# A change to a kernel

A Trainium2 kernel in Tile for eight cores. Each change is traced through the code before it is run; then its result is given, and at the end why.

## The inputs

From the reference program:

~~~python
kernel_name = 'mk_decoder_preln_d1_seqx_r4_e5970c'
~~~

The reference program's inputs, by name, type and shape, before any split over the cores:

~~~text
x: bfloat16 [4, 512, 512]
ctx_1024: bfloat16 [4, 512, 256]
L0_attn_Wqkv: bfloat16 [512, 6144]
L0_attn_Wz: bfloat16 [512, 2048]
L0_attn_Wb: bfloat16 [512, 16]
L0_attn_Wa: bfloat16 [512, 16]
L0_attn_conv_w: bfloat16 [6144, 1, 4]
L0_attn_A_log: bfloat16 [16]
L0_attn_dt_bias: bfloat16 [16]
L0_attn_norm_w: bfloat16 [128]
L0_attn_Wout: bfloat16 [2048, 512]
L0_xattn_Wq: bfloat16 [128, 256]
L0_xattn_bq: bfloat16 [128]
L0_xattn_Wk: bfloat16 [128, 256]
L0_xattn_bk: bfloat16 [128]
L0_ffn_A: bfloat16 [8, 64, 512]
L0_ffn_Bw: bfloat16 [8, 512, 64]
L0_ffn_Wg: bfloat16 [8, 512]
~~~

## The kernel

This version passes the check below.

~~~python
import numpy as np
import concourse.bass as bass
import concourse.tile as tile
from concourse import mybir
BF = mybir.dt.bfloat16
F32 = mybir.dt.float32
ACT = mybir.ActivationFunctionType
ALU = mybir.AluOpType
AX = mybir.AxisListType
NH = 8
NC = 4
NG = 4
P = 128
EPS6 = 1e-6
BATCH = ("core_a", "core_b")
LEVELS = [2, 4, 8, 16, 32, 64]
def input_shard_spec():
    return {
        "x": (BATCH, None, None),
        "ctx_1024": (BATCH, None, None),
        "L0_attn_Wz": (None, "hbm"),
        "L0_attn_Wb": (None, "hbm"),
        "L0_attn_Wa": (None, "hbm"),
        "L0_attn_A_log": ("hbm",),
        "L0_attn_dt_bias": ("hbm",),
        "L0_attn_Wout": ("hbm", None),
    }
def _consts():
    i = np.arange(P)
    ident = np.eye(P, dtype=np.float32)
    swap = np.zeros((P, P), np.float32)
    swap[i, (i + 64) % P] = 1.0
    upper = (i[:, None] <= i[None, :]).astype(np.float32)
    slower = (i[:, None] > i[None, :]).astype(np.float32)
    neg = np.where(i[:, None] <= i[None, :], 0.0, -30000.0).astype(np.float32)
    base = np.concatenate([ident, upper, slower, neg], axis=1)
    perm = np.stack([ident, swap])
    lm = []
    for s in [1] + LEVELS:
        bi = i[:, None] // s
        bt = i[None, :] // s
        lm.append(((bt % 2 == 1) & (bi == bt - 1)).astype(np.float32))
    ie = []
    for s in LEVELS:
        cols = i[(i // s) % 2 == 0]
        ie.append(ident[:, cols])
    return base, perm, np.concatenate(lm, axis=1), np.concatenate(ie, axis=1)
def kernel(tc: tile.TileContext, ins: dict, outs: list) -> None:
    nc = tc.nc
    ins = {k: v[tuple(slice(None) for _ in v.shape)] for k, v in ins.items()}
    x = ins["x"]
    ctx = ins["ctx_1024"]
    wqkv = ins["L0_attn_Wqkv"]
    out = outs[0][:, :, :]
    GROUPS = [list(range(8))]
    base_np, perm_np, lm_np, ie_np = _consts()
    import ml_dtypes
    bf = ml_dtypes.bfloat16
    base_d = nc.inline_tensor(base_np.astype(bf), name="c_base")
    perm_d = nc.inline_tensor(perm_np.astype(bf), name="c_perm")
    lm_d = nc.inline_tensor(lm_np.astype(bf), name="c_lm")
    ie_d = nc.inline_tensor(ie_np.astype(bf), name="c_ie")
    pid_s = nc.sync.partition_id()
    half_s = nc.sync.snap(pid_s % 2)
    pid_v = nc.vector.partition_id()
    partner_v = nc.vector.snap(((pid_v + 1) % 2) + (pid_v // 2) * 2)
    pools = []
    def pool(name, bufs, **kw):
        p = tc.tile_pool(name=name, bufs=bufs, **kw)
        r = p.__enter__()
        pools.append(p)
        return r
    cp = pool("const", 1)
    wp = pool("wts", 1)
    wk = pool("work", 2)
    sm = pool("small", 2)
    ps = pool("psum", 1, space=bass.MemoryType.PSUM)
    def psbig():
        return ps.tile([P, 512], F32, name="big", tag="big", bufs=3)
    def psinv():
        return ps.tile([P, 512], F32, name="inv", tag="inv", bufs=3)
    def pschain():
        return ps.tile([P, 512], F32, name="chain", tag="chain", bufs=2)
    def pstr():
        return ps.tile([P, 1024], BF, name="trp", tag="big", bufs=3)[:, 0:512]
    xt = cp.tile([P, NC, 512], BF, name="xt", tag="t4", bufs=3)
    xv = x[0].rearrange("(c p) d -> p c d", p=P)
    nc.sync.dma_start(out=xt[:, 0:2], in_=xv[:, 0:2])
    base = cp.tile([P, 4 * P], BF, name="base")
    nc.scalar.dma_start(out=base[:], in_=base_d[:, :])
    nc.sync.dma_start(out=xt[:, 2:4], in_=xv[:, 2:4])
    ident = base[:, 0:P]
    upper = base[:, P:2 * P]
    slower = base[:, 2 * P:3 * P]
    neg = base[:, 3 * P:4 * P]
    xwq = wk.tile([P, 2, 256], BF, name="xwq", tag="raw", bufs=8)
    nc.gpsimd.dma_start(out=xwq[:, 0, :], in_=ins["L0_xattn_Wq"])
    nc.gpsimd.dma_start(out=xwq[:, 1, :], in_=ins["L0_xattn_Wk"])
    ctxt = cp.tile([P, 4, 256], BF, name="ctxt", tag="t4", bufs=3)
    nc.gpsimd.dma_start(out=ctxt[:], in_=ctx[0].rearrange("(n p) c -> p n c", p=P))
    hp = cp.tile([P, 2, 8], BF, name="hp")
    nc.scalar.dma_start(out=hp[:, 0, :], in_=ins["L0_attn_A_log"].unsqueeze(0).broadcast_to([P, 8]))
    nc.scalar.dma_start(out=hp[:, 1, :], in_=ins["L0_attn_dt_bias"].unsqueeze(0).broadcast_to([P, 8]))
    wab = cp.tile([P, 4, 16], BF, name="wab")
    nc.scalar.dma_start(out=wab[:, :, 0:8], in_=ins["L0_attn_Wb"].rearrange("(k p) h -> p k h", p=P))
    nc.scalar.dma_start(out=wab[:, :, 8:16], in_=ins["L0_attn_Wa"].rearrange("(k p) h -> p k h", p=P))
    xb = cp.tile([P, 2], BF, name="xb")
    nc.scalar.dma_start(out=xb[:, 0:1], in_=ins["L0_xattn_bq"].unsqueeze(1))
    nc.scalar.dma_start(out=xb[:, 1:2], in_=ins["L0_xattn_bk"].unsqueeze(1))
    cw = wk.tile([24, P, 4], BF, name="cw", tag="raw", bufs=8)
    convw = ins["L0_attn_conv_w"].rearrange("(g e h p) o k -> g e h p (o k)", g=3, e=2, p=P)
    w3 = wqkv.rearrange("(k p) (g e c) -> p k g e c", p=P, g=3, e=2)
    wts = []
    def load_w(g):
        wt = wp.tile([P, 3, 4, 256], BF, name="wt", bufs=4)
        wts.append(wt)
        for q in (1, 2, 0):
            nc.sync.dma_start(
                out=wt[:, q],
                in_=w3[:, :, q, bass.ds(half_s, 1), g * 256:(g + 1) * 256].rearrange("p k e c -> p k (e c)"),
            )
            if g == 0:
                nc.sync.dma_start(
                    out=cw[q * 8:(q + 1) * 8],
                    in_=convw[q, bass.ds(half_s, 1)].rearrange("e h p k -> (e h) p k"),
                )
    load_w(0)
    lm = cp.tile([P, 7, P], BF, name="lm")
    nc.sync.dma_start(out=lm[:], in_=lm_d[:, :].rearrange("p (l f) -> p l f", l=7))
    ie = cp.tile([P, 6, 64], BF, name="ie")
    nc.sync.dma_start(out=ie[:], in_=ie_d[:, :].rearrange("p (l f) -> p l f", l=6))
    load_w(1)
    wz = cp.tile([P, 4, 1024], BF, name="wz", tag="b8", bufs=3)
    wzv = ins["L0_attn_Wz"].rearrange("(k p) c -> p k c", p=P)
    nc.sync.dma_start(out=wz[:, :, 0:512], in_=wzv[:, :, 0:512])
    perm = cp.tile([P, P], BF, name="perm")
    nc.sync.dma_start(out=perm[:], in_=perm_d[bass.ds(half_s, 1)].rearrange("e p f -> (e p) f"))
    load_w(2)
    load_w(3)
    nc.sync.dma_start(out=wz[:, :, 512:1024], in_=wzv[:, :, 512:1024])
    wo = cp.tile([P, NH, 512], BF, name="wo")
    nc.sync.dma_start(out=wo[:], in_=ins["L0_attn_Wout"].rearrange("(h p) d -> p h d", p=P))
    nw = cp.tile([P, 1], BF, name="nw")
    nc.sync.dma_start(out=nw[:], in_=ins["L0_attn_norm_w"].unsqueeze(1))
    wg = cp.tile([8, 512], BF, name="wg")
    nc.sync.dma_start(out=wg[:], in_=ins["L0_ffn_Wg"])
    xm = cp.tile([P, 2, 512], BF, name="xm")
    xh = x[0].rearrange("(r j e p) d -> r j p e d", r=2, j=2, e=2)
    for r in range(2):
        for j in range(2):
            nc.sync.dma_start(
                out=xm[j * 64:(j + 1) * 64, r],
                in_=xh[r, j, :, bass.ds(half_s, 1), :].rearrange("p e d -> p (e d)"),
            )
    fst = cp.tile([P, 2, 4, 512], BF, name="fst", tag="rx", bufs=2)
    fa = fst[:, 0]
    fb = fst[:, 1].rearrange("p m (e r) -> p m e r", e=8)
    nc.sync.dma_start(out=fa, in_=ins["L0_ffn_A"].rearrange("e r d -> (e r) d").rearrange("(m p) d -> p m d", p=P))
    for m in range(4):
        nc.sync.dma_start(out=fb[:, m], in_=ins["L0_ffn_Bw"][:, m * P:(m + 1) * P, :].rearrange("e o r -> o e r"))
    ones = cp.tile([P, P], BF, name="ones")
    nc.vector.memset(ones[:], 1.0)
    half_c = cp.tile([P, 8], F32, name="half_c")
    nc.vector.memset(half_c[:, 0:4], -0.5)
    nc.vector.memset(half_c[:, 4:8], 0.5)
    zt = [cp.tile([P, NC, P], BF, name="zt%d" % l) for l in range(6)]
    lo = [cp.tile([P, NC, P], BF, name="lo%d" % l) for l in range(6)]
    def presets():
        for l in range(6):
            nc.vector.memset(lo[l][:], 0.0)
            nc.vector.tensor_copy(out=zt[l][:], in_=ident.unsqueeze(1).broadcast_to([P, NC, P]))
    def layernorm(src, dst):
        st = sm.tile([P, 6], F32, name="lnst")
        mv = sm.tile([P, 2], F32, name="lnmv")
        rs = sm.tile([P, 1], F32, name="lnrs")
        nc.vector.bn_stats(out=st[:], in_=src)
        nc.vector.bn_aggr(out=mv[:], in_=st[:])
        nc.vector.tensor_scalar(out=rs[:], in0=mv[:, 1:2], scalar1=1e-5, scalar2=None, op0=ALU.add)
        nc.gpsimd.tensor_tensor(out=rs[:], in0=rs[:], in1=half_c[:, 0:1], op=ALU.pow)
        nc.vector.tensor_scalar(out=dst, in0=src, scalar1=mv[:, 0:1], scalar2=rs[:], op0=ALU.subtract, op1=ALU.mult)
    z0 = cp.tile([P, 1], F32, name="z0")
    eA = cp.tile([P, 8], F32, name="eA")
    nc.scalar.activation(out=eA[:], in_=hp[:, 0], func=ACT.Exp)
    warm = cp.tile([P, 8], F32, name="warm")
    nc.scalar.activation(out=warm[:], in_=eA[:], func=ACT.Softplus)
    xnT = cp.tile([P, 4, 512], BF, name="xnT")
    xn = cp.tile([P, NC, 512], BF, name="xn", tag="t4", bufs=3)
    lst = sm.tile([P, NC, 6], F32, name="lst", bufs=1)
    lmv = sm.tile([P, NC, 2], F32, name="lmv", bufs=1)
    lrs = sm.tile([P, NC], F32, name="lrs", bufs=1)
    for b in range(2):
        for c in (2 * b, 2 * b + 1):
            nc.vector.bn_stats(out=lst[:, c], in_=xt[:, c])
            nc.vector.bn_aggr(out=lmv[:, c], in_=lst[:, c])
        nc.vector.tensor_scalar(out=lrs[:, 2 * b:2 * b + 2], in0=lmv[:, 2 * b:2 * b + 2, 1], scalar1=1e-5, scalar2=None, op0=ALU.add)
        nc.gpsimd.tensor_tensor(out=lrs[:, 2 * b:2 * b + 2], in0=lrs[:, 2 * b:2 * b + 2], in1=half_c[:, 0:2], op=ALU.pow)
        for c in (2 * b, 2 * b + 1):
            nc.vector.tensor_scalar(out=xn[:, c], in0=xt[:, c], scalar1=lmv[:, c, 0:1], scalar2=lrs[:, c:c + 1], op0=ALU.subtract, op1=ALU.mult)
    for k in range(4):
        t = pstr()
        for c in range(NC):
            nc.tensor.transpose(t[:, c * P:(c + 1) * P], xn[:, c, k * P:(k + 1) * P], ident)
        if k % 2:
            nc.scalar.copy(out=xnT[:, k], in_=t[:])
        else:
            nc.vector.tensor_copy(out=xnT[:, k], in_=t[:])
    ctxT = [wk.tile([P, 512], BF, name="ctxT", tag="raw", bufs=8) for _ in range(2)]
    for cc in range(2):
        t = ps.tile([P, 1024], BF, name="trx", tag="chain", bufs=2)[:, 0:512]
        for n in range(4):
            nc.tensor.transpose(t[:, n * P:(n + 1) * P], ctxt[:, n, cc * P:(cc + 1) * P], ident)
        nc.scalar.copy(out=ctxT[cc][:], in_=t[:])
    xwT = wk.tile([P, 2, 2, P], BF, name="xwT", tag="raw", bufs=8)
    t = ps.tile([P, 1024], BF, name="trx", tag="chain", bufs=2)[:, 0:512]
    for w in range(2):
        for cc in range(2):
            nc.tensor.transpose(t[:, (w * 2 + cc) * P:(w * 2 + cc + 1) * P], xwq[:, w, cc * P:(cc + 1) * P], ident)
    nc.scalar.copy(out=xwT[:].rearrange("p a b f -> p (a b f)"), in_=t[:])
    xqk = cp.tile([P, 2, 512], BF, name="xqk", tag="t4", bufs=3)
    xbf = cp.tile([P, 2], F32, name="xbf")
    nc.vector.tensor_copy(out=xbf[:], in_=xb[:])
    for w in range(2):
        pp = pschain()
        for cc in range(2):
            nc.tensor.matmul(pp[:], lhsT=xwT[:, w, cc], rhs=ctxT[cc][:], start=(cc == 0), stop=(cc == 1))
        nc.scalar.activation(out=xqk[:, w], in_=pp[:], func=ACT.Identity, bias=xbf[:, w:w + 1])
    gp = psbig()
    for c in range(NC):
        for k in range(4):
            nc.tensor.matmul(gp[:, c * 16:(c + 1) * 16], lhsT=xnT[:, k, c * P:(c + 1) * P], rhs=wab[:, k], start=(k == 0), stop=(k == 3))
    gp3 = gp[:, 0:64].rearrange("p (c h) -> p c h", c=NC)
    sarg = cp.tile([P, NC, 16], F32, name="sarg")
    nc.vector.tensor_scalar(out=sarg[:, :, 0:8], in0=gp3[:, :, 0:8], scalar1=-1.0, scalar2=None, op0=ALU.mult)
    nc.vector.tensor_tensor(out=sarg[:, :, 8:16], in0=gp3[:, :, 8:16], in1=hp[:, 1].unsqueeze(1).broadcast_to([P, NC, 8]), op=ALU.add)
    sp = cp.tile([P, NC, 16], F32, name="sp")
    nc.scalar.activation(out=sp[:], in_=sarg[:], func=ACT.Softplus)
    beta = cp.tile([P, NH, NC], F32, name="beta")
    nc.scalar.activation(out=beta[:], in_=sp[:, :, 0:8].rearrange("p c h -> p h c"), func=ACT.Exp, scale=-1.0)
    nc.vector.tensor_scalar(out=z0[:], in0=beta[:, 0, 0:1], scalar1=2.0, scalar2=None, op0=ALU.is_gt)
    gneg = cp.tile([P, NH, NC], F32, name="gneg")
    nc.vector.tensor_tensor(out=gneg[:], in0=sp[:, :, 8:16].rearrange("p c h -> p h c"), in1=eA[:].unsqueeze(2).broadcast_to([P, NH, NC]), op=ALU.mult)
    gb = cp.tile([P, 32], BF, name="gb")
    nc.vector.tensor_scalar(out=gb[:], in0=gneg[:].rearrange("p h c -> p (h c)"), scalar1=-1.0, scalar2=None, op0=ALU.mult)
    gcol = psbig()
    nc.tensor.matmul(gcol[:, 0:32], lhsT=upper, rhs=gb[:], start=True, stop=True)
    nc.tensor.matmul(gcol[:, 32:64], lhsT=ones[:], rhs=gb[:], start=True, stop=True)
    nc.tensor.matmul(gcol[:, 64:96], lhsT=slower, rhs=gb[:], start=True, stop=True)
    gex = cp.tile([P, 96], F32, name="gex")
    nc.scalar.activation(out=gex[:], in_=gcol[:, 0:96], func=ACT.Exp)
    ngam = cp.tile([P, 32], F32, name="ngam")
    nc.vector.tensor_scalar(out=ngam[:], in0=gex[:, 0:32], scalar1=-1.0, scalar2=None, op0=ALU.mult)
    gC = gex[:, 32:64]
    eC = gex[:, 64:96]
    ET = cp.tile([P, NH, NC, P], BF, name="ET", tag="b8", bufs=3)
    GB = cp.tile([P, NH, NC, P], BF, name="GB", tag="b8", bufs=3)
    zb = cp.tile([P, 1], F32, name="zb")
    def decay(h):
        bt = wk.tile([P, NC, P], BF, name="bt", tag="raw", bufs=8)
        nc.vector.tensor_tensor(
            out=bt[:], in0=upper.unsqueeze(1).broadcast_to([P, NC, P]),
            in1=gb[:, h * 4:(h + 1) * 4].unsqueeze(2).broadcast_to([P, NC, P]), op=ALU.mult)
        btf = bt[:].rearrange("p c t -> p (c t)")
        e1 = psinv()
        nc.tensor.matmul(e1[:], lhsT=slower, rhs=btf, start=True, stop=False)
        nc.tensor.matmul(e1[:], lhsT=ident, rhs=neg.unsqueeze(1).broadcast_to([P, NC, P]), start=False, stop=True)
        nc.scalar.activation(out=ET[:, h].rearrange("p c t -> p (c t)"), in_=e1[:], func=ACT.Exp)
        e2 = psinv()
        nc.tensor.matmul(e2[:], lhsT=ones[:], rhs=btf, start=True, stop=True)
        nc.scalar.activation(out=GB[:, h].rearrange("p c t -> p (c t)"), in_=e2[:], func=ACT.Exp)
        if h == NH - 1:
            nc.vector.tensor_scalar(out=zb[:], in0=GB[:, h, 0, 0:1], scalar1=2.0, scalar2=None, op0=ALU.is_gt)
    attT = cp.tile([P, 4, 512], BF, name="attT")
    def softmax_part():
        att = cp.tile([P, 4, 512], BF, name="att", tag="t4", bufs=3)
        for m in range(4):
            pp = pschain()
            nc.tensor.matmul(pp[:], lhsT=xqk[:, 0, m * P:(m + 1) * P], rhs=xqk[:, 1], start=True, stop=True)
            mx = sm.tile([P, 1], F32, name="xmx")
            nc.vector.reduce_max(out=mx[:], in_=pp[:], axis=AX.X)
            nc.vector.tensor_scalar(out=mx[:], in0=mx[:], scalar1=-1.0, scalar2=z0[:], op0=ALU.mult, op1=ALU.add)
            ssum = sm.tile([P, 1], F32, name="xsum")
            ee = wk.tile([P, 512], BF, name="xee", tag="raw", bufs=8)
            nc.scalar.activation(out=ee[:], in_=pp[:], func=ACT.Exp, bias=mx[:], accum_out=ssum[:])
            rr = sm.tile([P, 1], F32, name="xrr")
            nc.vector.reciprocal(out=rr[:], in_=ssum[:])
            nc.vector.tensor_scalar(out=att[:, m], in0=ee[:], scalar1=rr[:], scalar2=None, op0=ALU.mult)
            yield 1.5
        for n in range(4):
            t = ps.tile([P, 1024], BF, name="trx", tag="chain", bufs=2)[:, 0:512]
            for m in range(4):
                nc.tensor.transpose(t[:, m * P:(m + 1) * P], att[:, m, n * P:(n + 1) * P], ident)
            nc.vector.tensor_copy(out=attT[:, n], in_=t[:])
            yield 3.0
    cwc = cp.tile([P, 24, 4], BF, name="cwc")
    def conv_cols():
        t = pstr()
        for k in range(4):
            nc.tensor.transpose(t[:, k * 24:(k + 1) * 24], cw[:, :, k], ident[0:24, 0:24])
        nc.vector.tensor_copy(out=cwc[:], in_=t[:, 0:96].rearrange("p (k t) -> p t k", k=4))
    def diags(g):
        dg = wp.tile([P, 3, 2, 4, P], BF, name="dg%d" % g)
        dgs[g] = dg
        for q in (1, 2, 0):
            for hh in range(2):
                ti = q * 8 + 2 * g + hh
                nc.gpsimd.tensor_tensor(
                    out=dg[:, q, hh], in0=ident.unsqueeze(1).broadcast_to([P, 4, P]),
                    in1=cwc[:, ti].unsqueeze(2).broadcast_to([P, 4, P]), op=ALU.mult)
                yield 1.2
    def ffn_weights():
        faT = cp.tile([P, 4, 512], BF, name="faT", tag="t4", bufs=3)
        fbT = cp.tile([P, 4, 512], BF, name="fbT", tag="t4", bufs=3)
        ffw.extend([faT, fbT])
        for k in range(4):
            t = pstr()
            for m in range(4):
                nc.tensor.transpose(t[:, m * P:(m + 1) * P], fa[:, m, k * P:(k + 1) * P], ident)
            nc.vector.tensor_copy(out=faT[:, k], in_=t[:])
            yield 3.0
        for k in range(4):
            t = pstr()
            for m in range(4):
                nc.tensor.transpose(t[:, m * P:(m + 1) * P], fb[:, m, 2 * k:2 * k + 2].rearrange("p e r -> p (e r)"), ident)
            nc.vector.tensor_copy(out=fbT[:, k], in_=t[:])
            yield 3.0
        wgT = cp.tile([P, 4, 8], BF, name="wgT")
        t = pstr()
        for k in range(4):
            nc.tensor.transpose(t[:, k * 8:(k + 1) * 8], wg[:, k * P:(k + 1) * P], ident[0:8, 0:8])
        nc.vector.tensor_copy(out=wgT[:].rearrange("p a b -> p (a b)"), in_=t[:, 0:32])
        ffw.append(wgT)
        yield 0.0
    KT, VS, KD, ATt, QG, TT, UU, MM, LTs, nsbs = {}, {}, {}, {}, {}, {}, {}, {}, {}, {}
    ZS = [cp.tile([P, 2, NH, P], BF, name="ZS%d" % i) for i in range(2)]
    oT = [cp.tile([P, NH, 2, 2, 64], BF, name="oT%d" % i) for i in range(2)]
    bcols, ermss = {}, {}
    tails = cp.tile([P, 4, 3, 2, 3], BF, name="tails")
    def project(u, q):
        r, g = u
        pp = psbig()
        for hh in range(2):
            for k in range(4):
                nc.tensor.matmul(pp[:, hh * 256:(hh + 1) * 256], lhsT=wts[g][:, q, k, hh * P:(hh + 1) * P], rhs=xnT[:, k, r * 256:(r + 1) * 256], start=(k == 0), stop=(k == 3))
        raw = wk.tile([P, 2, 260], BF, name="raw%d" % q, tag="raw", bufs=8)
        pv = pp[:].rearrange("p (h t) -> p h t", h=2)
        nc.scalar.copy(out=raw[:, :, 3:259], in_=pv)
        if r == 0:
            nc.vector.tensor_scalar(out=raw[:, :, 0:3], in0=pv[:, :, 0:3], scalar1=0.0, scalar2=None, op0=ALU.mult)
            nc.vector.tensor_copy(out=tails[:, g, q], in_=pv[:, :, 253:256])
        else:
            nc.vector.scalar_tensor_tensor(out=raw[:, :, 0:3], in0=pv[:, :, 0:3], scalar=0.0, in1=tails[:, g, q], op0=ALU.mult, op1=ALU.add)
        return raw
    def conv(u, q, raw, dst):
        pp = psbig()
        for hh in range(2):
            for k in range(4):
                nc.tensor.matmul(pp[:, hh * 256:(hh + 1) * 256], lhsT=dgs[u[1]][:, q, hh, k], rhs=raw[:, hh, k:k + 256], start=(k == 0), stop=(k == 3))
        nc.scalar.activation(out=dst[:], in_=pp[:], func=ACT.Silu, bias=sbias(u))
    def sbias(u):
        return zb[:] if u in ((0, 0), (0, 1)) else 0.0
    def pick(ap, u):
        r, g = u
        return ap[:, 2 * g:2 * g + 2, 2 * r:2 * r + 2]
    def h4(ap):
        return ap.rearrange("p (h j t) -> p h j t", h=2, j=2)
    def kpath(u):
        r, g = u
        KT[u] = wk.tile([P, 512], BF, name="KT", bufs=4)
        TT[u] = wk.tile([P, NC, P], BF, name="TT", bufs=3)
        bcols[u] = bcol = sm.tile([P, NC], F32, name="bcol", bufs=4)
        raw = project(u, 1)
        yield 1.0
        conv(u, 1, raw, KT[u])
        yield 1.5
        sq = wk.tile([P, 512], BF, name="sqk", tag="sq", bufs=1)
        nc.vector.tensor_tensor(out=sq[:], in0=KT[u][:], in1=KT[u][:], op=ALU.mult)
        npz = psbig()
        kk = psbig()
        for c in range(NC):
            sl = slice(c * P, (c + 1) * P)
            nc.tensor.matmul(kk[:, sl], lhsT=KT[u][:, sl], rhs=KT[u][:, sl], start=True, stop=True)
        for c in range(NC):
            nc.tensor.matmul(npz[:, c:c + 1], lhsT=sq[:, c * P:(c + 1) * P], rhs=ones[:, 0:1], start=True, stop=True)
        nsbs[u] = nsb = sm.tile([P, 4], F32, name="nsb", bufs=4)
        nc.vector.tensor_scalar(out=nsb[:], in0=npz[:, 0:4], scalar1=EPS6, scalar2=None, op0=ALU.add)
        rki = sm.tile([P, 4], F32, name="rki")
        nc.vector.reciprocal(out=rki[:], in_=nsb[:])
        nc.vector.tensor_tensor(out=bcol[:].rearrange("p (h j) -> p h j", h=2), in0=pick(beta, u), in1=rki[:].rearrange("p (h j) -> p h j", h=2), op=ALU.mult)
        LT = wk.tile([P, NC, P], BF, name="LT", bufs=2)
        LTs[u] = LT
        for c in range(NC):
            nc.vector.scalar_tensor_tensor(out=LT[:, c], in0=kk[:, c * P:(c + 1) * P], scalar=bcol[:, c:c + 1], in1=ET[:, 2 * g + c // 2, 2 * r + c % 2], op0=ALU.mult, op1=ALU.mult)
        yield 1.0
    def qvpath(u):
        r, g = u
        QT = wk.tile([P, 512], BF, name="QT", bufs=2)
        QG[u] = wk.tile([P, 512], BF, name="QG", bufs=3)
        VS[u] = wk.tile([P, NC, P], BF, name="VS", bufs=3)
        KD[u] = wk.tile([P, NC, P], BF, name="KD", bufs=3)
        ATt[u] = wk.tile([P, NC, P], BF, name="ATt", bufs=3)
        ermss[u] = sm.tile([P, NC], F32, name="erms", bufs=4)
        raw2 = project(u, 2)
        yield 1.3
        kt = pstr()
        for c in range(NC):
            nc.tensor.transpose(kt[:, c * P:(c + 1) * P], KT[u][:, c * P:(c + 1) * P], ident)
        nc.vector.tensor_tensor(
            out=h4(KD[u][:].rearrange("p c t -> p (c t)")), in0=h4(kt),
            in1=pick(eC.rearrange("p (h c) -> p h c", h=NH), u).unsqueeze(3).broadcast_to([P, 2, 2, P]), op=ALU.mult)
        raw0 = project(u, 0)
        yield 1.3
        pp = psbig()
        for c in range(NC):
            hh, j = c // 2, c % 2
            for k in range(4):
                nc.tensor.matmul(pp[:, c * P:(c + 1) * P], lhsT=raw2[:, hh, j * P + k:j * P + k + P], rhs=dgs[g][:, 2, hh, k], start=(k == 0), stop=(k == 3))
        vt = wk.tile([P, NC, P], BF, name="vt", bufs=1)
        nc.scalar.activation(out=vt[:].rearrange("p c t -> p (c t)"), in_=pp[:], func=ACT.Silu, bias=sbias(u))
        inv = sm.tile([P, 4], F32, name="invk")
        nc.gpsimd.tensor_tensor(out=inv[:], in0=nsbs[u][:], in1=half_c[:, 4:8], op=ALU.pow)
        nc.gpsimd.tensor_tensor(out=VS[u][:], in0=vt[:], in1=inv[:].unsqueeze(2).broadcast_to([P, NC, P]), op=ALU.mult)
        yield 1.5
        conv(u, 0, raw0, QT)
        yield 2.0
        sq = wk.tile([P, 512], BF, name="sqq", tag="sq", bufs=1)
        nc.vector.tensor_tensor(out=sq[:], in0=QT[:], in1=QT[:], op=ALU.mult)
        nc.gpsimd.tensor_tensor(out=h4(QG[u][:]), in0=h4(QT[:]), in1=pick(GB, u), op=ALU.mult)
        kq = psbig()
        for c in range(NC):
            sl = slice(c * P, (c + 1) * P)
            nc.tensor.matmul(kq[:, sl], lhsT=KT[u][:, sl], rhs=QT[:, sl], start=True, stop=True)
        nc.vector.tensor_tensor(out=h4(ATt[u][:].rearrange("p c t -> p (c t)")), in0=h4(kq[:]), in1=pick(ET, u), op=ALU.mult)
        yield 1.0
        npz = psbig()
        for c in range(NC):
            nc.tensor.matmul(npz[:, c:c + 1], lhsT=sq[:, c * P:(c + 1) * P], rhs=ones[:, 0:1], start=True, stop=True)
        nc.vector.tensor_scalar(out=ermss[u][:], in0=npz[:, 0:4], scalar1=EPS6, scalar2=EPS6 * 128.0 * 128.0, op0=ALU.add, op1=ALU.mult)
        yield 0.5
    def inverse(h):
        LT, T8 = LTs[h], TT[h]
        tn = wk.tile([P, NC, P], BF, name="tn", bufs=2)
        tmp = wk.tile([P, NC, P], BF, name="tmpl", bufs=1)
        nc.vector.tensor_tensor(out=tmp[:], in0=LT[:], in1=lm[:, 0].unsqueeze(1).broadcast_to([P, NC, P]), op=ALU.mult)
        nc.vector.tensor_tensor(out=T8[:], in0=ident.unsqueeze(1).broadcast_to([P, NC, P]), in1=tmp[:], op=ALU.subtract)
        pt = pstr()
        for u in range(NC):
            nc.tensor.transpose(pt[:, u * P:(u + 1) * P], T8[:, u], ident)
        nc.scalar.copy(out=tn[:].rearrange("p u t -> p (u t)"), in_=pt[:])
        yield 1.2
        for l, s in enumerate(LEVELS):
            nb = P // (2 * s)
            def cols(ap, odd):
                return ap.rearrange("p (b two s) -> p b two s", two=2, s=s)[:, :, odd, :]
            def colsu(ap, odd):
                return ap.rearrange("p u (b two s) -> p (u b) two s", two=2, s=s)[:, :, odd, :]
            def split(ap, odd):
                return ap.rearrange("p u (b two s) -> p u b two s", two=2, s=s)[:, :, :, odd, :]
            L, Z = lo[l], zt[l]
            eng = nc.vector
            eng.tensor_tensor(
                out=split(L[:], 1), in0=split(LT[:], 1),
                in1=cols(lm[:, l + 1], 1).unsqueeze(1).broadcast_to([P, NC, nb, s]), op=ALU.mult)
            zp = psinv()
            for u in range(NC):
                nc.tensor.matmul(zp[:, u * 64:(u + 1) * 64], lhsT=L[:, u], rhs=cols(tn[:, u], 0), start=True, stop=True)
            nc.vector.tensor_tensor(
                out=split(Z[:], 0),
                in0=ie[:, l].rearrange("p (b s) -> p b s", s=s).unsqueeze(1).broadcast_to([P, NC, nb, s]),
                in1=zp[:, 0:256].rearrange("p (u b s) -> p u b s", u=NC, s=s), op=ALU.subtract)
            yield 1.0
            p12 = psinv()
            if s < 64:
                for u in range(NC):
                    nc.tensor.matmul(p12[:, u * 64:(u + 1) * 64], lhsT=T8[:, u], rhs=cols(Z[:, u], 0), start=True, stop=True)
            for u in range(NC):
                nc.tensor.matmul(p12[:, 256 + u * 64:256 + (u + 1) * 64], lhsT=Z[:, u], rhs=cols(T8[:, u], 1), start=True, stop=True)
            if s < 64:
                nc.scalar.copy(out=colsu(tn[:], 0), in_=p12[:, 0:256].rearrange("p (b s) -> p b s", s=s))
            nc.scalar.copy(out=colsu(T8[:], 1), in_=p12[:, 256:512].rearrange("p (b s) -> p b s", s=s))
            yield 1.0
    def zproj(r):
        for j in range(2):
            c = 2 * r + j
            for hb in range(2):
                pp = psbig()
                for k in range(4):
                    nc.tensor.matmul(pp[:], lhsT=xnT[:, k, c * P:(c + 1) * P], rhs=wz[:, k, hb * 512:(hb + 1) * 512], start=(k == 0), stop=(k == 3))
                nc.scalar.activation(out=ZS[r][:, j, hb * 4:hb * 4 + 4].rearrange("p h v -> p (h v)"), in_=pp[:], func=ACT.Silu, bias=sbias((r, 0)))
                yield 3.0
    Mc = [cp.tile([P, P], BF, name="Mc%d" % h) for h in range(NH)]
    def chain(u, hh):
        r, g = u
        h = 2 * g + hh
        cb = pschain()
        for j in range(2):
            c = 2 * r + j
            i = hh * 2 + j
            sl = slice(i * P, (i + 1) * P)
            if c == 0:
                R = VS[u][:, i]
            else:
                nc.tensor.matmul(cb[:, 0:P], lhsT=KT[u][:, sl], rhs=MM[h, c][:], start=True, stop=True)
                Rt = wk.tile([P, P], BF, name="Rt", bufs=4)
                nc.vector.scalar_tensor_tensor(out=Rt[:], in0=cb[:, 0:P], scalar=ngam[:, h * 4 + c:h * 4 + c + 1], in1=VS[u][:, i], op0=ALU.mult, op1=ALU.add)
                R = Rt[:]
                yield 0.9
            nc.tensor.matmul(cb[:, P:2 * P], lhsT=TT[u][:, i], rhs=R, start=True, stop=True)
            U = wk.tile([P, P], BF, name="U", bufs=8)
            nc.scalar.activation(out=U[:], in_=cb[:, P:2 * P], func=ACT.Copy, scale=bcols[u][:, i:i + 1])
            UU[h, c] = U
            yield 0.9
            if c < NC - 1:
                nc.tensor.matmul(cb[:, 2 * P:3 * P], lhsT=KD[u][:, i], rhs=U[:], start=True, stop=True)
                Mn = Mc[h] if c == 1 else wk.tile([P, P], BF, name="M", bufs=6)
                if c == 0:
                    nc.vector.tensor_copy(out=Mn[:], in_=cb[:, 2 * P:3 * P])
                else:
                    nc.vector.scalar_tensor_tensor(out=Mn[:], in0=MM[h, c][:], scalar=gC[:, h * 4 + c:h * 4 + c + 1], in1=cb[:, 2 * P:3 * P], op0=ALU.mult, op1=ALU.add)
                MM[h, c + 1] = Mn
            yield 0.9
    def outp(u):
        r, g = u
        op = psbig()
        for i in range(NC):
            h, c = 2 * g + i // 2, 2 * r + i % 2
            o = op[:, i * P:(i + 1) * P]
            nc.tensor.matmul(o, lhsT=ATt[u][:, i], rhs=UU[h, c][:], start=True, stop=(c == 0))
            if c > 0:
                nc.tensor.matmul(o, lhsT=QG[u][:, i * P:(i + 1) * P], rhs=MM[h, c][:], start=False, stop=True)
        ssq = sm.tile([P, 4], F32, name="ssq")
        junk = wk.tile([P, P], BF, name="junk", bufs=1)
        for i in range(NC):
            nc.scalar.activation(out=junk[:], in_=op[:, i * P:(i + 1) * P], func=ACT.Square, accum_out=ssq[:, i:i + 1])
        ob = wk.tile([P, NC, P], BF, name="ob", bufs=2)
        nc.vector.tensor_tensor(
            out=h4(ob[:].rearrange("p c t -> p (c t)")), in0=h4(op[:]),
            in1=ZS[r][:, :, 2 * g:2 * g + 2].rearrange("p j h v -> p h j v"), op=ALU.mult)
        rr = sm.tile([P, 4], F32, name="rr")
        nc.vector.tensor_tensor(out=rr[:], in0=ssq[:], in1=ermss[u][:], op=ALU.add)
        nc.gpsimd.tensor_tensor(out=rr[:], in0=rr[:], in1=half_c[:, 0:4], op=ALU.pow)
        permr = wk.tile([P, NC, P], BF, name="permr", bufs=1)
        nc.gpsimd.tensor_tensor(
            out=permr[:], in0=perm[:].unsqueeze(1).broadcast_to([P, NC, P]),
            in1=rr[:].unsqueeze(2).broadcast_to([P, NC, P]), op=ALU.mult)
        yield 6.0
        ot = psbig()
        for i in range(NC):
            nc.tensor.matmul(ot[:, i * P:(i + 1) * P], lhsT=ob[:, i], rhs=permr[:, i], start=True, stop=True)
        for hh in range(2):
            nc.scalar.activation(out=oT[r][:, 2 * g + hh], in_=ot[:, hh * 256:(hh + 1) * 256].rearrange("p (j m f) -> p m j f", j=2, m=2), func=ACT.Copy, scale=nwf[:])
    chp, dgs = {}, {}
    ffw = []
    nwf = cp.tile([P, 1], F32, name="nwf")
    nc.vector.tensor_scalar(out=nwf[:], in0=nw[:], scalar1=float(128.0 ** 0.5), scalar2=None, op0=ALU.mult)
    class Merge:
        def __init__(self):
            self.items = []
        def add(self, t, gen):
            self.items.append([t, len(self.items), gen])
        def run(self):
            while self.items:
                it = min(self.items, key=lambda v: (v[0], v[1]))
                try:
                    it[0] += next(it[2])
                except StopIteration:
                    self.items.remove(it)
    def decays():
        for h in range(NH):
            decay(h)
            yield 1.0
    T = 14.0
    conv_cols()
    presets()
    mg = Merge()
    mg.add(-6.0, decays())
    mg.add(-9.0, softmax_part())
    for i in range(8):
        u = (i // 4, i % 4)
        t0 = i * T
        if i < 4:
            mg.add(t0 - 8.0, diags(i))
        mg.add(t0, kpath(u))
        mg.add(t0 + 6.5, inverse(u))
        mg.add(t0 + 3.0, qvpath(u))
        for hh in range(2):
            mg.add(t0 + 22.0 + 0.4 * hh, chain(u, hh))
        mg.add(t0 + 29.0, outp(u))
    mg.add(T, zproj(0))
    mg.add(4 * T, zproj(1))
    mg.add(1.5 * T, ffn_weights())
    recv, every = {}, {}
    def transpose4(src, name):
        t = pstr()
        for k in range(4):
            nc.tensor.transpose(t[:, k * P:(k + 1) * P], src[:, k * P:(k + 1) * P], ident)
        d = wk.tile([P, 4, P], BF, name=name, tag="raw", bufs=8)
        nc.scalar.copy(out=d[:].rearrange("p k t -> p (k t)"), in_=t[:])
        return d
    def center(src, dst):
        st = sm.tile([P, 6], F32, name="lnst")
        mv = sm.tile([P, 2], F32, name="lnmv")
        rs = sm.tile([P, 1], F32, name="lnrs")
        nc.vector.bn_stats(out=st[:], in_=src)
        nc.vector.bn_aggr(out=mv[:], in_=st[:])
        nc.vector.tensor_scalar(out=rs[:], in0=mv[:, 1:2], scalar1=1e-5, scalar2=None, op0=ALU.add)
        nc.vector.tensor_scalar(out=dst, in0=src, scalar1=mv[:, 0:1], scalar2=None, op0=ALU.subtract)
        nc.gpsimd.tensor_tensor(out=rs[:], in0=rs[:], in1=half_c[:, 0:1], op=ALU.pow)
        return rs
    def post(r):
        faT, fbT, wgT = ffw
        recv[r] = cp.tile([P, 8, 512], BF, name="recv%d" % r, tag="rx", bufs=2)
        pt, pm = psinv(), psinv()
        for h in range(NH):
            if h == NH - 2:
                yield 8.0
            nc.tensor.matmul(pt[:], lhsT=oT[r][:, h, 1].rearrange("p j f -> p (j f)"), rhs=wo[:, h], start=(h == 0), stop=(h == NH - 1))
            if h < NH - 2:
                nc.tensor.matmul(pm[:], lhsT=oT[r][:, h, 0].rearrange("p j f -> p (j f)"), rhs=wo[:, h], start=(h == 0), stop=False)
        snd = wk.tile([P, 512], BF, name="snd", tag="raw", bufs=8)
        nc.scalar.copy(out=snd[:], in_=pt[:])
        with tc.collective(replica_groups=GROUPS, shared_outs=[recv[r][:]], sems=1) as cc:
            (sem,) = cc.sems
            inc = cc.remote_dma_broadcast_einops(recv[r][:], snd[:], remote_sem=sem, repeat="R p f -> S p R f")
            cc.wait_inc(sem, inc, acquire=[recv[r][:]])
        for h in (NH - 2, NH - 1):
            nc.tensor.matmul(pm[:], lhsT=oT[r][:, h, 0].rearrange("p j f -> p (j f)"), rhs=wo[:, h], start=False, stop=(h == NH - 1))
        x12 = cp.tile([P, 2, 512], F32, name="x12", tag="x12")
        x1, x2 = x12[:, 0], x12[:, 1]
        nc.vector.tensor_tensor(out=x1, in0=pm[:], in1=xm[:, r], op=ALU.add)
        yield 6.0
        nc.vector.tensor_tensor(out=x1, in0=x1, in1=recv[r][:, bass.ds(partner_v, 1), :].rearrange("p e d -> p (e d)"), op=ALU.add)
        xl = wk.tile([P, 512], BF, name="xl", tag="raw", bufs=8)
        rs1 = center(x1, xl[:])
        yield 3.0
        xlT = transpose4(xl, "xlT")
        yield 2.0
        pp = psbig()
        for n in range(4):
            nc.tensor.matmul(pp[:], lhsT=xlT[:, n], rhs=attT[:, n], start=(n == 0), stop=(n == 3))
        nc.vector.scalar_tensor_tensor(out=x2, in0=pp[:], scalar=rs1[:], in1=x1, op0=ALU.mult, op1=ALU.add)
        xf = wk.tile([P, 512], BF, name="xf", tag="raw", bufs=8)
        rs2 = center(x2, xf[:])
        yield 4.0
        xfT = transpose4(xf, "xfT")
        yield 2.0
        lg = pschain()
        for k in range(4):
            nc.tensor.matmul(lg[:, 0:8], lhsT=xfT[:, k], rhs=wgT[:, k], start=(k == 0), stop=(k == 3))
        hpz = psbig()
        for k in range(4):
            nc.tensor.matmul(hpz[:], lhsT=xfT[:, k], rhs=faT[:, k], start=(k == 0), stop=(k == 3))
        mx = sm.tile([P, 1], F32, name="fmx")
        nc.vector.reduce_max(out=mx[:], in_=lg[:, 0:8], axis=AX.X)
        dl = sm.tile([P, 8], F32, name="fdl")
        nc.vector.tensor_scalar(out=dl[:], in0=lg[:, 0:8], scalar1=mx[:], scalar2=rs2[:], op0=ALU.subtract, op1=ALU.mult)
        th = sm.tile([P, 8], F32, name="fth")
        nc.scalar.activation(out=th[:], in_=dl[:], func=ACT.Tanh, scale=0.5)
        hit = sm.tile([P, 8], F32, name="fhit")
        nc.vector.tensor_scalar(out=hit[:], in0=dl[:], scalar1=0.0, scalar2=None, op0=ALU.is_ge)
        cum = sm.tile([P, 8], F32, name="fcum")
        nc.vector.tensor_tensor_scan(out=cum[:], data0=hit[:], data1=hit[:], initial=0.0, op0=ALU.add, op1=ALU.bypass)
        nc.vector.tensor_scalar(out=cum[:], in0=cum[:], scalar1=1.0, scalar2=4.0, op0=ALU.is_le, op1=ALU.mult)
        nc.vector.scalar_tensor_tensor(out=hit[:], in0=hit[:], scalar=rs2[:], in1=cum[:], op0=ALU.mult, op1=ALU.mult)
        den = sm.tile([P, 8], F32, name="fden")
        nc.vector.tensor_scalar(out=den[:], in0=th[:], scalar1=-1.0, scalar2=1.0, op0=ALU.mult, op1=ALU.add)
        nc.vector.reciprocal(out=den[:], in_=den[:])
        ex = sm.tile([P, 8], F32, name="fex")
        nc.vector.scalar_tensor_tensor(out=ex[:], in0=th[:], scalar=1.0, in1=den[:], op0=ALU.add, op1=ALU.mult)
        es = sm.tile([P, 1], F32, name="fes")
        nc.vector.reduce_sum(out=es[:], in_=ex[:], axis=AX.X)
        nc.vector.reciprocal(out=es[:], in_=es[:])
        nc.vector.tensor_scalar(out=hit[:], in0=hit[:], scalar1=es[:], scalar2=None, op0=ALU.mult)
        hm = wk.tile([P, 512], BF, name="hm", tag="raw", bufs=8)
        nc.vector.tensor_tensor(out=hm[:].rearrange("p (e r) -> p e r", e=8), in0=hpz[:].rearrange("p (e r) -> p e r", e=8), in1=hit[:].unsqueeze(2).broadcast_to([P, 8, 64]), op=ALU.mult)
        yield 5.0
        hT = transpose4(hm, "hT")
        yield 2.0
        every[r] = cp.tile([P, 8, 512], BF, name="every%d" % r, tag="rx", bufs=2)
        ov = out.rearrange("b (r j e p) d -> r j e p b d", r=2, j=2, e=2)
        yp = psbig()
        for k in range(4):
            nc.tensor.matmul(yp[:], lhsT=hT[:, k], rhs=fbT[:, k], start=(k == 0), stop=(k == 3))
        x3 = wk.tile([P, 512], BF, name="x3", tag="raw", bufs=8)
        nc.vector.tensor_tensor(out=x3[:], in0=yp[:], in1=x2, op=ALU.add)
        with tc.collective(replica_groups=GROUPS, shared_outs=[every[r][:]], sems=1) as cc:
            (sem,) = cc.sems
            inc = cc.remote_dma_broadcast_einops(every[r][:], x3[:], remote_sem=sem, repeat="R p f -> S p R f")
            cc.wait_inc(sem, inc, acquire=[every[r][:]])
        for j in range(2):
            for e in range(2):
                eng = nc.sync if e == 0 else nc.scalar
                eng.dma_start(
                    out=ov[r, j, e],
                    in_=every[r][j * 64:(j + 1) * 64].rearrange("p (b e) d -> p b e d", e=2)[:, :, e, :])
        yield 0.0
    mg.add(3 * T + 30.0, post(0))
    mg.add(7 * T + 28.0, post(1))
    mg.run()
    for p in reversed(pools):
        p.__exit__(None, None, None)
~~~

## The check

Each version is built for the chip and then run in the instruction-level simulator with its race detector on. The run must end, and the outputs must be finite and agree with the reference within bounds. A version can fail by a data race, a semaphore race, a deadlock, NaN or inf, wrong values, a read of memory that it has not written, or a refusal by the build. The simulator fills memory that was never written with NaN and refuses most reads of bytes that still belong to an earlier tile. Tile gives a tile its slot at its first write; tiles of one tag take their slots in the order in which the code first writes them, while other ready work may be reordered; a deadlock over slots is found when the kernel is built.

## Change 1, to the kernel above

~~~diff
--- before.py
+++ after.py
@@ -430,7 +430,6 @@
             sl = slice(c * P, (c + 1) * P)
             nc.tensor.matmul(kq[:, sl], lhsT=KT[u][:, sl], rhs=QT[:, sl], start=True, stop=True)
         nc.vector.tensor_tensor(out=h4(ATt[u][:].rearrange("p c t -> p (c t)")), in0=h4(kq[:]), in1=pick(ET, u), op=ALU.mult)
-        yield 1.0
         npz = psbig()
         for c in range(NC):
             nc.tensor.matmul(npz[:, c:c + 1], lhsT=sq[:, c * P:(c + 1) * P], rhs=ones[:, 0:1], start=True, stop=True)
@@ -568,7 +567,7 @@
         for h in range(NH):
             decay(h)
             yield 1.0
-    T = 14.0
+    T, TK = 14.0, 13.0
     conv_cols()
     presets()
     mg = Merge()
@@ -576,18 +575,18 @@
     mg.add(-9.0, softmax_part())
     for i in range(8):
         u = (i // 4, i % 4)
-        t0 = i * T
+        t0, tk = i * T, i * TK
         if i < 4:
-            mg.add(t0 - 8.0, diags(i))
-        mg.add(t0, kpath(u))
-        mg.add(t0 + 6.5, inverse(u))
+            mg.add(tk - 8.0, diags(i))
+        mg.add(tk, kpath(u))
+        mg.add(tk + 6.5, inverse(u))
         mg.add(t0 + 3.0, qvpath(u))
         for hh in range(2):
-            mg.add(t0 + 22.0 + 0.4 * hh, chain(u, hh))
-        mg.add(t0 + 29.0, outp(u))
+            mg.add(tk + 22.0 + 0.4 * hh, chain(u, hh))
+        mg.add(max(t0, tk) + 29.0, outp(u))
     mg.add(T, zproj(0))
-    mg.add(4 * T, zproj(1))
-    mg.add(1.5 * T, ffn_weights())
+    mg.add(4 * T + 16.0, zproj(1))
+    mg.add(2 * T, ffn_weights())
     recv, every = {}, {}
     def transpose4(src, name):
         t = pstr()
@@ -609,10 +608,10 @@
     def post(r):
         faT, fbT, wgT = ffw
         recv[r] = cp.tile([P, 8, 512], BF, name="recv%d" % r, tag="rx", bufs=2)
-        pt, pm = psinv(), psinv()
+        pt, pm = (psbig(), psbig()) if r == 0 else (psinv(), psinv())
         for h in range(NH):
-            if h == NH - 2:
-                yield 8.0
+            if h == NH - 2 and r == 1:
+                yield 9.0
             nc.tensor.matmul(pt[:], lhsT=oT[r][:, h, 1].rearrange("p j f -> p (j f)"), rhs=wo[:, h], start=(h == 0), stop=(h == NH - 1))
             if h < NH - 2:
                 nc.tensor.matmul(pm[:], lhsT=oT[r][:, h, 0].rearrange("p j f -> p (j f)"), rhs=wo[:, h], start=(h == 0), stop=False)
@@ -693,8 +692,8 @@
                     out=ov[r, j, e],
                     in_=every[r][j * 64:(j + 1) * 64].rearrange("p (b e) d -> p b e d", e=2)[:, :, e, :])
         yield 0.0
-    mg.add(3 * T + 30.0, post(0))
-    mg.add(7 * T + 28.0, post(1))
+    mg.add(7 * TK + 9.0, post(0))
+    mg.add(7 * T + 27.0, post(1))
     mg.run()
     for p in reversed(pools):
         p.__exit__(None, None, None)
~~~

### Trace

1. The diff, in order.
- `qvpath`: one `yield 1.0` goes, between the `ATt` write and the `npz` norm; touches tag "sq" (bufs=1) and PSUM tag "big".
- `T, TK = 14.0, 13.0`: a second period.
- Main loop: `diags`, `kpath`, `inverse`, `chain` move to `tk = 13i`; `qvpath` and `outp` stay on `t0 = 14i`. Tags: KT, TT, LT, tn, U, M, VS, KD, "chain", "inv".
- `zproj(1)` moves from 56 to 72, `ffn_weights` from 21 to 28 (`ZS[1]`, tags "t4" and "rx").
- `post`: for r=0 `pt, pm` come from "big" and the inner yield is skipped; r=1 keeps "inv" and yields 9.0.
- `post(0)` starts at 7*13+9 = 100 (was 72), `post(1)` at 125 (was 126).

2. Code order is set by `Merge.run`, which takes the smallest (time, index). Two of the things that can break are a Python object or tile read before its write in that order, and a tile needing a slot whose holder is still accessed later. Each moved generator is tested for both.

3. Removed yield. `qvpath` runs segments at t0+3, 4.3, 5.6, 7.1, 9.1. Now `sq`, `kq` and `npz` share the segment at 14i+9.1. With the yield kept, i=6 would hold "sq" from 93.1 to 94.1 while `kpath(7)` writes its own `sq` at 91+2.5 = 93.5, a one-slot cycle. With it removed, `sq` is written and read by `npz` before any other generator runs. `kq` and `npz` take two of three "big" slots, and `kq` is read by the `ATt` product before `npz` is written. Clean.

4. Reads before writes, per unit.
- i=0: tk=t0=0. `zb` is written by `decay(7)` at -6+7 = 1.0, and the `conv` in `kpath(0)` reads it at 1.0. The tie goes to the lower index: decays 0, kpath 3. Written first.
- `diags(i)` runs from 13i-8 to 13i-2, before `conv` at 13i+1.
- `VS[u]` is written at 14i+5.6 and read by the chain from 13i+22. At i=7 that is 103.6 against 113. `KD` at 102.3 is earlier still.
- `inverse(7)` runs 97.5 to 109.7, so `TT` is complete before the chain at 113.
- The i=7 chain last computes U at 117.0; `outp(7)` starts at `max(98, 91) + 29` = 127.
- `tails` and `MM[h, 2]` come from r=0 units four places earlier. Nothing is read early.

5. Do the slots survive the faster k side?
- KT, 4 slots: tile i+4 is written at 13i+53. Last reads of tile i are 14i+9.1 (`kq`) and about 13i+25.1 (chain); at i=3 these are 51.1 and 64.1 against 92.
- TT, 3: rewritten at 13i+45.5, last read about 13i+26.
- LT, 2: rewritten at 13i+28.5, last read 13i+17.7. tn, 2: rewritten at 13i+32.5, last used by 13i+18.7.
- U, 8, four per unit: `chain(i+2)` first writes at 13i+48, `outp(i)` reads at 14i+29; at i=5, 113 against 99.
- M, 6, two per unit: `chain(i+3)` writes no earlier than 13i+61, after `outp(i)`.
- VS, KD, QG, ATt, 3 each: rewritten 42 later on the t0 clock; the latest read is `outp` at t0+29, against t0+51.1 for ATt and QG.
- nsb and bcol, 4 each: rewritten at 13i+54.5, read by 14i+5.6 and 13i+26.
Every last access precedes the rewrite.

6. `zt[l]` and `lo[l]` are single tiles shared by all inverses. Each inverse spans 12.2 and the next starts 13 later, and `Z[l]` is written and read one step apart. Tile access order covers the rest.

7. "chain", 2 slots: does `lg = pschain()` in `post(0)` meet both held? `post(0)` segments fall at 100, 106, 109, 111, 115, 117, 122, 124, so `lg` comes at 117. The chains of i=7 start at 113 and 113.4. With hh=0 the accesses are at 113, 113.9, 114.8, 115.7, 116.6; the 117.5 segment touches no `cb`. So the first `cb` is last read at 116.6 and its slot serves `lg`, whichever way the tie of hh=1 near 117.0 falls. The margin is 0.4, but the order holds.

8. "big" in `post(0)`: `pt` and `pm` take two of three slots. With no inner yield, the `snd` copy and the `x1` add both fall in the same segment, so neither stays live into another generator. The h=6 and h=7 matmuls on `pm` follow under `for h in (NH - 2, NH - 1)`, the last with stop. The two accumulations sit in different banks; the Trainium skill states that a `first_mm` clears only its own bank, so interleaving them is harmless.

9. "inv" in `post(1)`: two of three slots held from 125 to 134. `inverse(7)` ended at 109.7 and the decays at 1, so no one competes. Heads 0–5 of `oT[1]` are done by `outp(6)` at 119; heads 6 and 7 are written at 127+6 = 133, before 134.

10. `post(0)` inputs: `ffw` holds three entries after 28+24 = 52, before the unpack at 100. `oT[0]` ends at 77. `ZS[1]` is written at 72, 75, 78, 81, first read by `outp(4)` at 85. For "t4", `faT` at 28 and `fbT` at 40 need slots of xn, xqk or att, all finished by 6.

11. "rx", 2 slots, first writes: fst, recv0 (100), every0 (124), recv1 (134 or later), every1 (158). `post(0)` ends at 124, before `post(1)` at 125, so the collectives keep their order on every core. `x12`, one slot: last read at 124, next written at 134. The inner workings of `tc.collective` are not printed; no new pattern is asked of it.

12. "raw", 8 slots: `xl` lives 106–109, `hm` 117–122. The last projections are at 101 and 102.3, read by 105.1, so few slots are held at once.

13. No size, operand or arithmetic changes; only order and PSUM tags move. The riskiest new access is `lg` at 117, closed by the hh=0 chain's last `cb` access at 116.6; next is the one-slot "sq", closed by the removed yield. No fault was found, so the forecast is a pass.

Verdict before the run: it passes the check (chance of passing: 91 in 100).

### Result

The version passed the check.

## Why change 1 passed

A near version deadlocked:

~~~text
concourse.bass_interp.DeadlockException: Deadlock detected!
Tile sqk_2649 (needed by I-2650, InstTensorTensor from kernel.py::376) is waiting for a slot of tag 'sq' of pool 'work' (bufs=1); all of that tag's slots are held by sqq_2640.
If the tiles on a line above must be live at the same time, raise bufs= for their tag or give some of them another tag.
Core 0, ins I-2657, InstMatmult from kernel.py::383 deadlocked waiting for instruction I-2650, InstTensorTensor from kernel.py::376 to complete in instruction I-2657
Core 0, ins I-2658, InstMatmult from kernel.py::383 deadlocked waiting for instruction I-2650, InstTensorTensor from kernel.py::376 to complete in instruction I-2658
[cut]
~~~

From that version to this one:

~~~diff
--- before.py
+++ after.py
@@ -431,5 +431,4 @@
             nc.tensor.matmul(kq[:, sl], lhsT=KT[u][:, sl], rhs=QT[:, sl], start=True, stop=True)
         nc.vector.tensor_tensor(out=h4(ATt[u][:].rearrange("p c t -> p (c t)")), in0=h4(kq[:]), in1=pick(ET, u), op=ALU.mult)
-        yield 1.0
         npz = psbig()
         for c in range(NC):
@@ -613,5 +612,5 @@
         for h in range(NH):
             if h == NH - 2 and r == 1:
-                yield 8.0
+                yield 9.0
             nc.tensor.matmul(pt[:], lhsT=oT[r][:, h, 1].rearrange("p j f -> p (j f)"), rhs=wo[:, h], start=(h == 0), stop=(h == NH - 1))
             if h < NH - 2:
@@ -695,5 +694,5 @@
         yield 0.0
     mg.add(7 * TK + 9.0, post(0))
-    mg.add(7 * TK + 28.0, post(1))
+    mg.add(7 * T + 27.0, post(1))
     mg.run()
     for p in reversed(pools):
~~~

The place that decides is tag "sq", which has one slot (`tag="sq", bufs=1`). `qvpath` writes `sqq` at 14i+9.1 and `kpath(i+1)` writes `sqk` at 13i+15.5. In the passing kernel above both ran on `T`, so `sqk` came at 14i+16.5, well clear of `sqq`. With `TK` = 13 the gap shrinks by one per unit. At i=6 `sqq` is written at 93.1 and `sqk` at 93.5.

In the near version `yield 1.0` still stood between the `sqq` write and the `npz` matmuls that read it, so those matmuls came at 94.1. `sqk` was then written in code order between the write and the last read of `sqq`. The message says this: `sqk_2649` waits for a slot of 'sq', "all of that tag's slots are held by sqq_2640". That the pair is units 6 and 7 follows from the count; the message names no units.

Without the yield, the `sqq` write, `kq` and `npz` form one segment that `Merge.run` cannot split, so `sqq`'s last read precedes `sqk`. The deciding rule, that a tag's slot is granted at first write in code order, is in the check's text.

`post(1)` is also close: after `yield 9.0` it reads heads 6 and 7 of `oT[1]` at 134, and `outp(7)` writes them at 133. In the near version it would have read them at 119 + 8 = 127, before that write: a second fault, which the message does not report and which the other two changed lines remove.

On a chip. No chip run of this version is shown, and a pass in the simulator leaves that open.

The trace in hindsight. The forecast was right. Step 3 decided it: it found 93.1, 93.5 and 94.1 and the one-slot cycle, which is the near version's message. Step 9 rightly closed `oT[1]` at 133 against 134.

Step 5 is off on U: "at i=5, 113 against 99". At 113 `chain(7)` writes `Rt`; its first U comes one `yield 0.9` later, at 113.9, so the slot holds anyway. Its 64.1 for `KT` at i=3 is off too: a chain with r=0 skips `Rt` at c=0 and last reads `KT` at 63.2, still before 92.

Step 13 calls "`lg` at 117" the riskiest access. The near run failed at tag "sq", which the step ranks next; in this version both margins are 0.4.

The pass settles, for the simulator, step 7's slot for `lg` and step 11, which rested on the unprinted workings of `tc.collective`.

To carry over. When generators merged by time are moved onto different periods, compute for every unit the write and last read of each one-slot tag they share; a yield that lets another generator's first write fall between the two can deadlock the build, as it did in the near version.
